# A change to a kernel

A Trainium2 kernel in Tile. Each change is traced through the code before it is run; then its result is given, and at the end why.

## The inputs

From the reference program:

~~~python
kernel_name = 'mk_adj_preln_d2_adj_512_d5d6c1'
def setup_inputs(seed: int = 0):
    np.random.seed(seed)
    _w = jnp.asarray
    def _rec_inputs():
        import jax
        import jax.numpy as jnp
        _gk = jax.random.key(seed)
        x = -0.0002928 + 1 * jax.random.normal(jax.random.fold_in(_gk, 1), (64, 256, 512), jnp.float32)
        _w = (1.0 + jnp.arange(256, dtype=jnp.float32)) ** -0.5
        _w = _w / _w.mean()
        _pij = jnp.clip(0.0625 * _w[:, None] * _w[None, :], 0.0, 1.0)
        _a = jax.random.uniform(jax.random.fold_in(_gk, 2), (256, 256)) < _pij
        _af = _a.astype(jnp.float32)
        adj = _af
        return x, adj
    x, adj = _rec_inputs()
    def _L0_gnn_setup():
        import jax, jax.numpy as jnp
        import numpy as np
        B, N, D, H = (4, 2048, 512, 8)
        HD = D // H
        key = jax.random.key(seed)
        ks = jax.random.split(key, 10)
        x = jax.random.normal(ks[0], (B, N, D), dtype=jnp.float32)
        adj = (jax.random.uniform(ks[1], (N, N)) < 0.1).astype(jnp.float32)
        s = 1.0 / np.sqrt(D)
        Wq = jax.random.normal(ks[2], (D, D), dtype=jnp.float32) * s
        Wk = jax.random.normal(ks[3], (D, D), dtype=jnp.float32) * s
        Wv = jax.random.normal(ks[4], (D, D), dtype=jnp.float32) * s
        Wo = jax.random.normal(ks[5], (D, D), dtype=jnp.float32) * s
        bq = jnp.zeros((D,), jnp.float32)
        bk = jnp.zeros((D,), jnp.float32)
        bv = jnp.zeros((D,), jnp.float32)
        bo = jnp.zeros((D,), jnp.float32)
        return {'x': x, 'adj': adj, 'Wq': Wq, 'bq': bq, 'Wk': Wk, 'bk': bk, 'Wv': Wv, 'bv': bv, 'Wo': Wo, 'bo': bo}
    _L0_gnn_all = _L0_gnn_setup()
    _L0_gnn_in = {k: v for k, v in _L0_gnn_all.items() if k in ('Wq', 'bq', 'Wk', 'bk', 'Wv', 'bv', 'Wo', 'bo', )}
    del _L0_gnn_all
    def _L1_gnn_setup():
        import jax, jax.numpy as jnp
        import numpy as np
        ALPHA = 0.2
        key = jax.random.key(seed)
        k0, k1, k2, k3 = jax.random.split(key, 4)
        B, N, C, F = (64, 1024, 512, 512)
        x = jax.random.normal(k0, (B, N, C), dtype=jnp.float32)
        W = jax.random.normal(k1, (C, F), dtype=jnp.float32) * (1.414 / np.sqrt(C + F))
        a = jax.random.normal(k2, (2 * F, 1), dtype=jnp.float32) * (1.414 / np.sqrt(2 * F + 1))
        beta = jnp.ones((1,), dtype=jnp.float32)
        mask = (jax.random.uniform(k3, (N, N)) < 0.3).astype(jnp.float32)
        return {'x': x, 'W': W, 'a': a, 'beta': beta, 'mask': mask}
    _L1_gnn_all = _L1_gnn_setup()
    _L1_gnn_in = {k: v for k, v in _L1_gnn_all.items() if k in ('W', 'a', 'beta', )}
    del _L1_gnn_all
    return {
        "x": x,
        "adj": adj,
        "L0_gnn_Wq": _L0_gnn_in["Wq"],
        "L0_gnn_bq": _L0_gnn_in["bq"],
        "L0_gnn_Wk": _L0_gnn_in["Wk"],
        "L0_gnn_bk": _L0_gnn_in["bk"],
        "L0_gnn_Wv": _L0_gnn_in["Wv"],
        "L0_gnn_bv": _L0_gnn_in["bv"],
        "L0_gnn_Wo": _L0_gnn_in["Wo"],
        "L0_gnn_bo": _L0_gnn_in["bo"],
        "L1_gnn_W": _L1_gnn_in["W"],
        "L1_gnn_a": _L1_gnn_in["a"],
        "L1_gnn_beta": _L1_gnn_in["beta"],
    }
~~~

## The kernel

This version passes the check below. Lines that stand in the diff are not repeated here, as marked.

~~~python
from contextlib import ExitStack
import concourse.bass as bass
import concourse.tile as tile
from concourse import mybir
from concourse.masks import make_identity
from concourse._compat import with_exitstack
F32 = mybir.dt.float32
I32 = mybir.dt.int32
AF = mybir.ActivationFunctionType
ALU = mybir.AluOpType
AX = mybir.AxisListType
ENG = mybir.EngineType
PSUM = bass.MemoryType.PSUM
P = 128
EPS = 1e-5
ALPHA = 0.2
SAFE = 1.0e30
@with_exitstack
def kernel_body(ctx: ExitStack, tc: tile.TileContext, x, adj, wq, bq, wk, bk, wv, bv, wo, bo, w, a, beta, out):
    nc = tc.nc
    B, N, D = x.shape
    H = 8
    HD = D // H
    HH = HD // 2
# ... lines 25 to 47 stand in the diff
    nc.gpsimd.memset(ones, 1.0)
    mhalf = const.tile([P, NT], F32, name="mhalf")
# ... lines 50 to 91 stand in the diff
        for k in range(NT):
# ... lines 93 to 334 stand in the diff
        nc.vector.tensor_scalar(ok, acc[:, j, :], SAFE, None, ALU.is_le)
        nc.vector.tensor_reduce(bad[:, j:j + 1], ok, AX.X, ALU.min)
    nc.vector.tensor_scalar(bad, bad, -1.0, 1.0, ALU.mult, ALU.add)
    ps = bank("count")
    nc.tensor.matmul(ps[:1, :2], ones[:, :1], bad, start=True, stop=True)
    count = const.tile([1, 1], F32, name="count_f")
    nc.vector.tensor_reduce(count, ps[:1, :2], AX.X, ALU.add)
# ... lines 342 to 370 stand in the diff
                for t in range(NT):
                    nc.scalar.activation(s[:, t, :], s[:, t, :], AF.Exp, bias=nmax[:, t:t + 1],
# ... lines 373 to 396 stand in the diff
def kernel(**inputs):
    import numpy as _np
    import concourse.bacc as _bacc
    import concourse.tile as _tile
    from concourse import mybir as _mybir
    from concourse.bass_utils import run_bass_kernel_spmd as _run
    nc = _bacc.Bacc("TRN2", target_bir_lowering=False, num_devices=1)
    arrays, args = {}, []
    for name in _INS:
        a = _np.ascontiguousarray(inputs[name])
        arrays[f"in_{name}_dram"] = a
        args.append(nc.dram_tensor(f"in_{name}_dram", a.shape, _mybir.dt.from_np(a.dtype), kind="ExternalInput").ap())
    for i, (shape, dtype) in enumerate(_OUTS):
        dt = _mybir.dt.from_np(_np.dtype(dtype))
        args.append(nc.dram_tensor(f"out_{i}_dram", shape, dt, kind="ExternalOutput").ap())
    with _tile.TileContext(nc) as tc:
        kernel_body(tc, *args)
    r = _run(nc, [arrays], core_ids=[0])
    got = tuple(r.results[0][f"out_{i}_dram"] for i in range(len(_OUTS)))
    return got[0]
~~~

## The check

Each version is built for the chip and then run in the instruction-level simulator with its race detector on. The run must end, and the outputs must be finite and agree with the reference within bounds. A version can fail by a data race, a semaphore race, a deadlock, NaN or inf, wrong values, a read of memory that it has not written, or a refusal by the build. The simulator fills memory that was never written with NaN and refuses most reads of bytes that still belong to an earlier tile. Tile gives a tile its slot at its first write; tiles of one tag take their slots in the order in which the code first writes them, while other ready work may be reordered; a deadlock over slots is found when the kernel is built. The race detector takes semaphore waits and drains, with what follows from them, as order. Queue order serves between TensorE's matmuls and transposes, except in the row-tile case below; on another engine it does not order a compute instruction's write after an earlier compute instruction's read, whatever the distance. It also counts as data races, when nothing orders them, two engines on one PSUM bank and 32-partition quadrant, reads included; two matmuls from different row tiles of one tiling mode into one bank and quadrant; and two Pool instructions in which different Q7 cores both read or both write the same 16 partitions, the cores being counted from each operand's start partition. A wait on an engine's compute instruction covers its earlier compute instructions. Most reads of SBUF or PSUM bytes last written under another tensor's name are refused, padding included.

## Change 1, to the kernel above

~~~diff
--- before.py
+++ after.py
@@ -25,23 +25,29 @@
     NT = N // P
     DC = D // P
     QSCALE = 1.0 / 8.0
-    assert HD == 64 and N == 256 and D == 512
+    NP = B // 2
+    assert HD == 64 and N == 256 and D == 512 and B % 2 == 0
     const = ctx.enter_context(tc.tile_pool(name="const", bufs=1))
-    X, XN, HT, QT, KT, V, PT, PP, OT, Y, H2, SC, ATT, ET, ZT, RS = ({} for _ in range(16))
     pools = {}
     def sb(shape, tag, name, bufs=2):
         return pools["sb"].tile(shape, F32, tag=tag, name=name, bufs=bufs)
+    BUFS = {"set": 13, "qk": 9, "v": 4, "pt": 4, "y": 4, "xr": 3, "e": 2, "eT": 2, "m": 2, "c": 2, "u": 4}
+    def blk(tag, name):
+        return sb([P, 2, N], tag, name, BUFS[tag])
     def bank(name):
         return pools["ps"].tile([P, 512], F32, tag="ps", name=name, bufs=8)
-    def load(b, src):
-        X[b] = sb([P, NT, D], "x", f"x_{b}", 4)
-        nc.sync.dma_start(X[b], src)
-    def graph(t, b):
-        return t[b].rearrange("(t p) c -> p t c", p=P)
+    def two(ps):
+        return ps.rearrange("p (j n) -> p j n", j=2)
     main = ExitStack()
     pools["sb"] = main.enter_context(tc.tile_pool(name="sb", bufs=1))
     pools["ps"] = main.enter_context(tc.tile_pool(name="ps", bufs=1, space=PSUM))
-    load(0, graph(x, 0))
+    XT, A, QK, V, PT, PP, OT, XR, Y, H2, SC, ATT, ET = ({} for _ in range(13))
+    def load(p):
+        for g in (2 * p, 2 * p + 1):
+            for t in range(NT):
+                XT[g, t] = sb([P, D], "xt", f"x_{g}_{t}", 4)
+                nc.sync.dma_start(XT[g, t], x[g, t * P:(t + 1) * P, :])
+    load(0)
     ident = const.tile([P, P], F32, name="ident")
     make_identity(nc, ident)
     ones = const.tile([P, P], F32, name="ones")
@@ -50,42 +56,45 @@
     nc.gpsimd.memset(mhalf, -0.5)
     acc = const.tile([P, 2, N], F32, name="acc")
     nc.gpsimd.memset(acc, 0.0)
-    def weight(name, src):
-        t = const.tile([P, DC, D], F32, name=name)
-        nc.sync.dma_start(t, src.rearrange("(c p) f -> p c f", p=P))
-        return t
+    def rows_in_order(src):
+        return src.rearrange("(r c p) f -> r p c f", r=2, c=2)
+    def wo_rows(src):
+        return src.rearrange("(q i s d) f -> q i d s f", q=2, i=4, s=2, d=HH)
+    def weight(name, src, permuted=False):
+        raw = const.tile([P, 3, 2, N], F32, name=f"{name}_b")
+        b12 = blk("set", f"{name}_b12")
+        tt = const.tile([P, 4, 2, N], F32, name=f"{name}_t")
+        for dst, r, f in ((raw[:, 0], 0, 0), (raw[:, 1], 1, 0), (b12, 0, 1), (raw[:, 2], 1, 1)):
+            if permuted:
+                for i in range(4):
+                    nc.sync.dma_start(dst[i * HH:(i + 1) * HH], wo_rows(src)[r, i, :, :, f * N:(f + 1) * N])
+            else:
+                nc.sync.dma_start(dst, rows_in_order(src)[r, :, :, f * N:(f + 1) * N])
+        b11, b21, b22 = (raw[:, i] for i in range(3))
+        t1, t2, t3, t4 = (tt[:, i] for i in range(4))
+        nc.vector.tensor_tensor(t1, b12, b11, ALU.subtract)
+        nc.vector.tensor_tensor(t2, b22, t1, ALU.subtract)
+        nc.vector.tensor_tensor(t3, b12, b22, ALU.subtract)
+        nc.vector.tensor_tensor(t4, b21, t2, ALU.subtract)
+        return {1: b11, 2: b21, 3: b22, 4: t4, 5: t1, 6: t2, 7: t3}, b12
     def column(name, src):
         t = const.tile([P, DC], F32, name=name)
         with nc.allow_non_contiguous_dma(reason="a bias, once"):
             nc.sync.dma_start(t, src.rearrange("(c p) -> p c", p=P))
         return t
-    def row(name, src):
-        t = const.tile([P, src.shape[0]], F32, name=name)
-        nc.sync.dma_start(t, src.partition_broadcast(P))
-        return t
-    wq_sb = weight("wq", wq)
-    wk_sb = weight("wk", wk)
+    WQ, _ = weight("wq", wq)
+    WK, _ = weight("wk", wk)
     bq_sb = column("bq", bq)
     bk_sb = column("bk", bk)
     adj_sb = const.tile([P, NT, N], F32, name="adj_sb")
     nc.sync.dma_start(adj_sb, adj.rearrange("(t p) k -> p t k", p=P))
-    wv_sb = weight("wv", wv)
-    bv_sb = row("bv", bv)
-    bo_sb = row("bo", bo)
-    if B > 1:
-        load(1, graph(x, 1))
-    wo_sb = const.tile([P, DC, D], F32, name="wo")
-    wo_v = wo.rearrange("(q i s d) f -> i d q s f", q=2, i=4, s=2, d=HH)
-    for i in range(4):
-        for q in range(2):
-            nc.sync.dma_start(wo_sb[i * HH:(i + 1) * HH, 2 * q:2 * q + 2, :], wo_v[i, :, q])
-    w_sb = weight("w", w)
-    beta_sb = row("beta", beta)
-    betai = const.tile([P, P], F32, name="betai")
+    WV, _ = weight("wv", wv)
+    betai = const.tile([P, 3 * P], F32, name="betai")
     war = const.tile([P, 2, D], F32, name="war")
     maskT = const.tile([P, NT, N], F32, name="maskT")
+    bo2 = const.tile([P, D], F32, name="bo2")
     def masks():
-        m = sb([P, NT, N], "e", "mask")
+        m = blk("e", "mask")
         nc.vector.tensor_scalar(m, adj_sb, -1.0, 1.0, ALU.mult, ALU.add)
         nc.scalar.activation(m, m, AF.Exp, scale=-1.0e9)
         ps = bank("maskt")
@@ -93,242 +102,397 @@
             for t in range(NT):
                 nc.tensor.transpose(ps[:, k * N + t * P:k * N + (t + 1) * P], m[:, t, k * P:(k + 1) * P], ident)
         nc.vector.tensor_copy(maskT, ps)
+    def along(ps, cols):
+        for c, col in enumerate(cols):
+            dg = sb([P, P], "dg", "dg")
+            nc.gpsimd.tensor_scalar(dg, ident, col, 1.0, ALU.mult, ALU.mult)
+            nc.tensor.matmul(ps[:, c * P:(c + 1) * P], ones, dg, start=True, stop=True)
+    def project_b():
+        WO, b12 = weight("wo", wo, True)
+        nc.sync.dma_start(bo2, bo.partition_broadcast(P))
+        bvc = sb([P, DC], "bvc", "bvc", 1)
+        with nc.allow_non_contiguous_dma(reason="a bias, once"):
+            bv_v = bv.rearrange("(q i s d) -> i d q s", q=2, i=4, s=2, d=HH)
+            for i in range(4):
+                nc.sync.dma_start(bvc[i * HH:(i + 1) * HH].rearrange("p (q s) -> p q s", q=2), bv_v[i])
+        ps = bank("pbo")
+        for c in range(DC):
+            cb = sb([P, P], "dg", f"bvb_{c}")
+            nc.vector.tensor_scalar(cb, ones, bvc[:, c:c + 1], None, ALU.mult)
+            for f in range(2):
+                b = ((WO[1], b12), (WO[2], WO[3]))[c // 2][f]
+                nc.tensor.matmul(ps[:, f * N:(f + 1) * N], cb, b[:, c % 2, :], start=(c == 0 and f == 0),
+                                 stop=(c == DC - 1), skip_group_check=True)
+        nc.vector.tensor_tensor(bo2, bo2, ps, ALU.add)
+        return WO
     def project_a():
-        nc.vector.tensor_scalar(betai, ident, beta_sb, None, ALU.mult)
-        wa = sb([P, DC, 2], "wa", "wa", 1)
+        WW, b12 = weight("w", w)
+        bt = sb([P, 1], "bt", "beta", 1)
+        nc.sync.dma_start(bt, beta.partition_broadcast(P))
+        nc.gpsimd.memset(betai, 0.0)
+        nc.vector.tensor_scalar(betai[:, P:2 * P], ident, bt, None, ALU.mult)
+        wa = sb([P, 2, DC, 2], "wa", "wa", 1)
         for j in range(2):
-            aj = sb([P, D], "o", f"a_{j}")
+            aj = sb([P, D], "xr", f"a_{j}", BUFS["xr"])
             nc.sync.dma_start(aj, a[j * D:(j + 1) * D, 0].partition_broadcast(P))
             for c in range(DC):
-                prod = sb([P, D], "t", f"prod_{j}_{c}")
-                nc.vector.tensor_tensor(prod, w_sb[:, c, :], aj, ALU.mult)
-                nc.vector.tensor_reduce(wa[:, c, j:j + 1], prod, AX.X, ALU.add)
+                for f in range(2):
+                    b = ((WW[1], b12), (WW[2], WW[3]))[c // 2][f]
+                    prod = sb([P, N], "pp", f"prod_{j}_{c}_{f}", 4)
+                    nc.vector.scalar_tensor_tensor(prod, b[:, c % 2, :], 1.0, aj[:, f * N:(f + 1) * N], op0=ALU.mult,
+                                                   op1=ALU.mult, accum_out=wa[:, j, c, f:f + 1])
+        nc.vector.tensor_tensor(wa[:, :, :, 0], wa[:, :, :, 0], wa[:, :, :, 1], ALU.add)
         for j in range(2):
             ps = bank(f"pwa_{j}")
-            for c in range(DC):
-                dg = sb([P, P], "dg", f"dga_{j}_{c}")
-                nc.vector.tensor_scalar(dg, ident, wa[:, c, j:j + 1], None, ALU.mult)
-                nc.tensor.matmul(ps[:, c * P:(c + 1) * P], ones, dg, start=True, stop=True)
+            along(ps, [wa[:, j, c, 0:1] for c in range(DC)])
             nc.vector.tensor_copy(war[:, j, :], ps)
-    def moments(src, name):
+        return WW
+    def moments(tiles, name):
         st = sb([P, NT, 6], "st", f"st_{name}", 3)
         mv = sb([P, NT, 2], "mv", f"mv_{name}", 3)
         rstd = sb([P, NT], "rstd", f"rstd_{name}", 3)
-        for t in range(NT):
-            nc.vector.bn_stats(st[:, t, :], src[:, t, :])
-            nc.vector.bn_aggr(mv[:, t, :], st[:, t, :])
+        nmr = sb([P, NT], "nmr", f"nmr_{name}", 3)
+        for t in range(NT):
+            if isinstance(tiles[t], tuple):
+                st2 = sb([P, 2, 6], "st2", f"st2_{name}_{t}", 4)
+                for f in range(2):
+                    nc.vector.bn_stats(st2[:, f, :], tiles[t][f])
+                nc.vector.bn_aggr(mv[:, t, :], st2)
+            else:
+                nc.vector.bn_stats(st[:, t, :], tiles[t])
+                nc.vector.bn_aggr(mv[:, t, :], st[:, t, :])
         nc.vector.tensor_scalar(rstd, mv[:, :, 1], EPS, None, ALU.add)
         nc.gpsimd.tensor_tensor(rstd, rstd, mhalf, ALU.pow)
-        return mv, rstd
-    def norm(b):
-        mv, rstd = moments(X[b], f"x{b}")
-        XN[b] = sb([P, NT, D], "ln", f"ln_{b}")
-        for t in range(NT):
-            nc.vector.tensor_scalar(XN[b][:, t, :], X[b][:, t, :], mv[:, t, 0:1], rstd[:, t:t + 1],
-                                    ALU.subtract, ALU.mult)
-        nc.gpsimd.tensor_tensor(X[b], X[b], bo_sb.unsqueeze(1).to_broadcast([P, NT, D]), ALU.add)
-    def norm_t(b):
-        xn = XN.pop(b)
-        HT[b] = sb([P, DC, N], "hT", f"hT_{b}")
-        for t in range(NT):
-            ps = bank(f"tr_h_{b}_{t}")
-            for c in range(DC):
-                nc.tensor.transpose(ps[:, c * P:(c + 1) * P], xn[:, t, c * P:(c + 1) * P], ident)
-            dst, src = HT[b][:, :, t * P:(t + 1) * P], ps.rearrange("p (c q) -> p c q", c=DC)
-            if t % 2:
-                nc.scalar.activation(dst, src, AF.Relu)
-            else:
-                nc.vector.tensor_scalar(dst, src, 0.0, None, ALU.max)
-        QT[b] = sb([P, DC, N], "qT", f"qT_{b}")
-        KT[b] = sb([P, DC, N], "kT", f"kT_{b}")
-    def project_qk(b, d):
-        ps = bank(f"qk_{b}_{d}")
-        for j, wj in enumerate((wq_sb, wk_sb)):
-            for c in range(DC):
-                nc.tensor.matmul(ps[:, j * N:(j + 1) * N], wj[:, c, d * P:(d + 1) * P], HT[b][:, c, :],
-                                 start=(c == 0), stop=(c == DC - 1))
-        nc.vector.tensor_scalar(QT[b][:, d, :], ps[:, :N], bq_sb[:, d:d + 1], None, ALU.add)
-        nc.scalar.activation(KT[b][:, d, :], ps[:, N:], AF.Identity, bias=bk_sb[:, d:d + 1])
-    def project_v(b):
-        V[b] = sb([P, NT, D], "v", f"v_{b}")
-        for t in range(NT):
-            ps = bank(f"pv_{b}_{t}")
-            for c in range(DC):
-                nc.tensor.matmul(ps, HT[b][:, c, t * P:(t + 1) * P], wv_sb[:, c, :],
-                                 start=(c == 0), stop=(c == DC - 1))
-            nc.vector.tensor_tensor(V[b][:, t, :], ps, bv_sb, ALU.add)
-        HT.pop(b)
+        nc.vector.scalar_tensor_tensor(nmr, mv[:, :, 0], -1.0, rstd, op0=ALU.mult, op1=ALU.mult)
+        return rstd, nmr
+    def unit(name, mm, put11, put12, put21, put22):
+        st = {}
+        def first():
+            st["a"] = bank(f"{name}_p1")
+            mm(1, st["a"], True)
+            st["u2"] = blk("u", f"{name}_u2")
+            nc.scalar.copy(st["u2"], two(st["a"]))
+        def fourth():
+            st["d"] = bank(f"{name}_p4")
+            mm(4, st["d"], True)
+        def second():
+            mm(2, st["a"], False)
+            put11(st["a"])
+        def sixth():
+            c = bank(f"{name}_p6")
+            mm(6, c, True)
+            nc.vector.tensor_tensor(st["u2"], two(c), st["u2"], ALU.add)
+        def seventh():
+            c = bank(f"{name}_p7")
+            mm(7, c, True)
+            st["u3"] = blk("u", f"{name}_u3")
+            nc.vector.tensor_tensor(st["u3"], two(c), st["u2"], ALU.add)
+        def fifth():
+            st["b"] = bank(f"{name}_p5")
+            mm(5, st["b"], True)
+            put22(st["b"], st["u3"])
+            put21(st["d"], st["u3"])
+        def third():
+            mm(3, st["b"], False)
+            put12(st["b"], st["u2"])
+        return [first, fourth, second, sixth, seventh, fifth, third]
+    def combine(s, a21=None, a22=None):
+        v, sub, add = nc.vector, ALU.subtract, ALU.add
+        for i, kind in ((7, "s3"), (5, "s1"), (6, "s2"), (3, "s4")):
+            s[i] = blk("set", f"{kind}_{s['name']}")
+        a21(s[7], sub, s[1])
+        a22(s[5], add, s["a21"])
+        v.tensor_tensor(s[6], s[5], s[1], sub)
+        v.tensor_tensor(s[3], s[2], s[6], sub)
+    def norm(p):
+        for g in (2 * p, 2 * p + 1):
+            rstd, nmr = moments([XT[g, t] for t in range(NT)], f"x{g}")
+            for t in range(NT):
+                nc.scalar.activation(XT[g, t], XT[g, t], AF.Identity, bias=nmr[:, t:t + 1], scale=rstd[:, t:t + 1])
+    def norm_t(p):
+        s = A["h", p] = {"name": f"h{p}"}
+        pss = {}
+        for gi in range(2):
+            g = 2 * p + gi
+            for half in range(2):
+                ps = pss[gi, half] = bank(f"tr_{g}_{half}")
+                for c in range(2):
+                    for t in range(NT):
+                        f0 = (2 * half + c) * P
+                        nc.tensor.transpose(ps[:, c * N + t * P:c * N + (t + 1) * P], XT[g, t][:, f0:f0 + P], ident)
+                dst = blk("set", f"h_{g}_{half}")
+                nc.scalar.activation(dst, two(ps), AF.Relu)
+                s[(1, 2, "a21", 4)[2 * gi + half]] = dst
+        def relu_of(ps):
+            return lambda dst, op, other: nc.vector.scalar_tensor_tensor(dst, two(ps), 0.0, other, op0=ALU.max, op1=op)
+        combine(s, relu_of(pss[1, 0]), relu_of(pss[1, 1]))
+        for g in (2 * p, 2 * p + 1):
+            for t in range(NT):
+                XT.pop((g, t))
+    def unit_qk(p, ft):
+        s = A["h", p]
+        def mm(i, ps, start):
+            for j, wj in enumerate((WQ, WK)):
+                for c in range(2):
+                    nc.tensor.matmul(ps[:, j * N:(j + 1) * N], wj[i][:, c, ft * P:(ft + 1) * P], s[i][:, c, :],
+                                     start=(start and j == 0 and c == 0), stop=(c == 1), skip_group_check=True)
+        def new(gi, fh):
+            d = 2 * fh + ft
+            QK[2 * p + gi, d] = blk("qk", f"qk_{2 * p + gi}_{d}")
+            return QK[2 * p + gi, d], (bq_sb[:, d:d + 1], bk_sb[:, d:d + 1])
+        def put11(ps):
+            dst, bias = new(0, 0)
+            for j in range(2):
+                nc.scalar.activation(dst[:, j, :], ps[:, j * N:(j + 1) * N], AF.Identity, bias=bias[j])
+        def put(gi, fh):
+            def do(ps, u):
+                dst, bias = new(gi, fh)
+                for j in range(2):
+                    nc.vector.scalar_tensor_tensor(dst[:, j, :], ps[:, j * N:(j + 1) * N], bias[j], u[:, j, :],
+                                                   op0=ALU.add, op1=ALU.add)
+            return do
+        return unit(f"qk_{p}_{ft}", mm, put11, put(0, 1), put(1, 0), put(1, 1))
+    def nodes_mm(s, wj):
+        def mm(i, ps, start):
+            for t in range(NT):
+                for c in range(2):
+                    nc.tensor.matmul(ps[:, t * N:(t + 1) * N], s[i][:, c, t * P:(t + 1) * P], wj[i][:, c, :],
+                                     start=(start and t == 0 and c == 0), stop=(c == 1), skip_group_check=True)
+        return mm
+    def unit_v(p):
+        def new(gi, fh):
+            V[2 * p + gi, fh] = blk("v", f"v_{2 * p + gi}_{fh}")
+            return V[2 * p + gi, fh]
+        def put(gi, fh):
+            return lambda ps, u: nc.vector.tensor_tensor(new(gi, fh), two(ps), u, ALU.add)
+        return unit(f"v_{p}", nodes_mm(A["h", p], WV), lambda ps: nc.scalar.copy(new(0, 0), two(ps)),
+                    put(0, 1), put(1, 0), put(1, 1))
     def scores(b, q):
         pss = [bank(f"sc_{b}_{q}_{i}") for i in range(4)]
         for pair in range(2):
+            qk = QK[b, 2 * q + pair]
             for k in range(NT):
                 for h in range(2):
                     hs = slice(h * HD, (h + 1) * HD)
-                    nc.tensor.matmul(pss[2 * pair + h][:, k * N:(k + 1) * N],
-                                     KT[b][hs, 2 * q + pair, k * P:(k + 1) * P], QT[b][hs, 2 * q + pair, :],
-                                     start=True, stop=True)
+                    nc.tensor.matmul(pss[2 * pair + h][:, k * N:(k + 1) * N], qk[hs, 1, k * P:(k + 1) * P],
+                                     qk[hs, 0, :], start=True, stop=True)
         for i in range(4):
-            pt = PT[b, q, i] = sb([P, NT, N], "pt", f"pt_{b}_{q}_{i}", 8)
-            nc.scalar.activation(pt, pss[i], AF.Exp, scale=QSCALE)
+            pt = PT[b, q, i] = blk("pt", f"pt_{b}_{q}_{i}")
+            nc.scalar.activation(pt, two(pss[i]), AF.Exp, scale=QSCALE)
             nc.gpsimd.tensor_tensor(pt, pt, maskT, ALU.mult)
-            pp = PP[b, q, i] = sb([P, N], "pp", f"pp_{b}_{q}_{i}", 8)
+            pp = PP[b, q, i] = sb([P, N], "pp", f"pp_{b}_{q}_{i}", 4)
             nc.gpsimd.tensor_tensor(pp, pt[:, 0, :], pt[:, 1, :], ALU.add)
-    def weigh(b, q, pts, name):
+        for pair in range(2):
+            QK.pop((b, 2 * q + pair))
+    def weigh(v, pts, name):
         ps = bank(f"av_{name}")
         for s in range(2):
             for k in range(NT):
                 for i in range(4):
-                    c0 = (4 * q + i) * HD + s * HH
-                    nc.tensor.matmul(ps[i * HH:(i + 1) * HH, s * N:(s + 1) * N], V[b][:, k, c0:c0 + HH],
+                    c0 = i * HD + s * HH
+                    nc.tensor.matmul(ps[i * HH:(i + 1) * HH, s * N:(s + 1) * N], v[:, k, c0:c0 + HH],
                                      pts[i][:, k, :], start=(k == 0), stop=(k == NT - 1))
         return ps
     def values(b, q):
-        if q == 0:
-            OT[b] = sb([P, DC, N], "oT", f"oT_{b}", 3)
-        ps = weigh(b, q, [PT.pop((b, q, i)) for i in range(4)], f"{b}_{q}")
+        ps = weigh(V.pop((b, q)), [PT.pop((b, q, i)) for i in range(4)], f"{b}_{q}")
         sums = bank(f"sm_{b}_{q}")
         for i in range(4):
             nc.tensor.matmul(sums[i * HH:(i + 1) * HH, :N], ones[:, :HH], PP.pop((b, q, i)), start=True, stop=True)
         rec = sb([P, N], "rec", f"rec_{b}_{q}")
         nc.vector.reciprocal(rec, sums[:, :N])
-        nc.vector.tensor_tensor(acc[:, 0, :], acc[:, 0, :], sums[:, :N], ALU.add)
+        nc.vector.tensor_tensor(acc[:, 0, :], sums[:, :N], acc[:, 0, :], ALU.add)
         nc.gpsimd.tensor_tensor(acc[:, 1, :], acc[:, 1, :], rec, ALU.add)
-        nc.vector.tensor_tensor(OT[b][:, 2 * q:2 * q + 2, :], ps.rearrange("p (s n) -> p s n", s=2),
-                                rec.unsqueeze(1).to_broadcast([P, 2, N]), ALU.mult)
-    def project_o(b):
-        Y[b] = sb([P, NT, D], "y", f"y_{b}", 3)
-        for t in range(NT):
-            ps = bank(f"po_{b}_{t}")
-            for c in range(DC):
-                nc.tensor.matmul(ps, OT[b][:, c, t * P:(t + 1) * P], wo_sb[:, c, :],
-                                 start=(c == 0), stop=(c == DC - 1))
-            nc.vector.tensor_tensor(Y[b][:, t, :], ps, X[b][:, t, :], ALU.add)
-        for d in (OT, X, QT, KT, V):
-            d.pop(b)
-    def gat_nodes(b):
-        mv, rstd = moments(Y[b], f"y{b}")
-        nmr = sb([P, NT], "nmr", f"nmr_{b}", 3)
-        nc.vector.scalar_tensor_tensor(nmr, mv[:, :, 0], -1.0, rstd, op0=ALU.mult, op1=ALU.mult)
-        h2 = H2[b] = sb([P, NT, D], "h2", f"h2_{b}", 3)
-        sc = SC[b] = sb([P, NT, 2], "s12", f"s12_{b}", 3)
-        for t in range(NT):
-            nc.scalar.activation(h2[:, t, :], Y[b][:, t, :], AF.Relu, bias=nmr[:, t:t + 1], scale=rstd[:, t:t + 1])
+        OT[b, q] = blk("set", f"oT_{b}_{q}")
+        nc.vector.tensor_tensor(OT[b, q], two(ps), rec.unsqueeze(1).to_broadcast([P, 2, N]), ALU.mult)
+    def combine_o(p):
+        s = A["o", p] = {"name": f"o{p}"}
+        for i, key in ((1, (0, 0)), (2, (0, 1)), ("a21", (1, 0)), (4, (1, 1))):
+            s[i] = OT.pop((2 * p + key[0], key[1]))
+        def of(src):
+            return lambda dst, op, other: nc.gpsimd.tensor_tensor(dst, src, other, op)
+        combine(s, of(s["a21"]), of(s[4]))
+    def residual(p, gi, fh):
+        g = 2 * p + gi
+        r = XR[g, fh] = blk("xr", f"xr_{g}_{fh}")
+        nc.sync.dma_start(r, x[g].rearrange("(t p) c -> p t c", p=P)[:, :, fh * N:(fh + 1) * N])
+        nc.gpsimd.tensor_tensor(r, r, bo2[:, fh * N:(fh + 1) * N].unsqueeze(1).to_broadcast([P, 2, N]), ALU.add)
+    def unit_o(p):
+        def new(gi, fh):
+            g = 2 * p + gi
+            Y[g, fh] = blk("y", f"y_{g}_{fh}")
+            return Y[g, fh], XR.pop((g, fh))
+        def put11(ps):
+            y, r = new(0, 0)
+            nc.vector.tensor_tensor(y, two(ps), r, ALU.add)
+        def put22(ps, u):
+            y, r = new(1, 1)
+            nc.vector.tensor_tensor(y, two(ps), u, ALU.add)
+            nc.vector.tensor_tensor(y, y, r, ALU.add)
+        def put(gi, fh):
+            def do(ps, u):
+                y, r = new(gi, fh)
+                nc.vector.tensor_tensor(two(ps), two(ps), u, ALU.add)
+                nc.vector.tensor_tensor(y, two(ps), r, ALU.add)
+            return do
+        return unit(f"o_{p}", nodes_mm(A.pop(("o", p)), WO), put11, put(0, 1), put(1, 0), put22)
+    def gat_nodes(g):
+        rstd, nmr = moments([(Y[g, 0][:, t, :], Y[g, 1][:, t, :]) for t in range(NT)], f"y{g}")
+        h2 = H2[g] = sb([P, NT, D], "h2", f"h2_{g}")
+        sc = SC[g] = sb([P, NT, 2], "s12", f"s12_{g}", 3)
+        for t in range(NT):
+            for f in range(2):
+                nc.scalar.activation(h2[:, t, f * N:(f + 1) * N], Y[g, f][:, t, :], AF.Relu, bias=nmr[:, t:t + 1],
+                                     scale=rstd[:, t:t + 1])
             for j in range(2):
-                pr = sb([P, D], "t", f"pr_{b}_{t}_{j}")
+                pr = sb([P, D], "m", f"pr_{g}_{t}_{j}", BUFS["m"])
                 nc.vector.scalar_tensor_tensor(pr, h2[:, t, :], 1.0, war[:, j, :], op0=ALU.mult, op1=ALU.mult,
                                                accum_out=sc[:, t, j:j + 1])
-    def gat_scores(b):
-        sc = SC.pop(b)
-        ps = bank(f"pe_{b}")
-        for t in range(NT):
-            dg = sb([P, P], "dg", f"dg_{b}_{t}")
-            nc.gpsimd.tensor_scalar(dg, ident, sc[:, t, 1:2], 1.0, ALU.mult, ALU.mult)
-            nc.tensor.matmul(ps[:, t * P:(t + 1) * P], ones, dg, start=True, stop=True)
-        raw = sb([P, NT, N], "raw", f"raw_{b}")
-        for t in range(NT):
-            nc.scalar.activation(raw[:, t, :], ps[:, :N], AF.Identity, bias=sc[:, t, 0:1])
-        e = ATT[b] = sb([P, NT, N], "e", f"e_{b}")
-        nc.vector.scalar_tensor_tensor(e, raw, ALPHA, raw, op0=ALU.mult, op1=ALU.max)
+    def gat_scores(g):
+        sc = SC.pop(g)
+        ps = bank(f"pe_{g}")
+        along(ps, [sc[:, t, 1:2] for t in range(NT)])
+        e = ATT[g] = blk("e", f"e_{g}")
+        for t in range(NT):
+            nc.scalar.activation(e[:, t, :], ps[:, :N], AF.Identity, bias=sc[:, t, 0:1])
+        nc.vector.scalar_tensor_tensor(e, e, ALPHA, e, op0=ALU.mult, op1=ALU.max)
         nc.vector.tensor_tensor(e, e, adj_sb, ALU.mult)
-        nmax = sb([P, NT], "gmax", f"gmax_{b}", 3)
-        ssum = sb([P, NT], "gsum", f"gsum_{b}", 3)
+        nmax = sb([P, NT], "gmax", f"gmax_{g}", 3)
+        ssum = sb([P, NT], "gsum", f"gsum_{g}", 3)
         nc.vector.tensor_reduce(nmax, e, AX.X, ALU.max, negate=True)
         for t in range(NT):
             nc.scalar.activation(e[:, t, :], e[:, t, :], AF.Exp, bias=nmax[:, t:t + 1],
                                  accum_out=ssum[:, t:t + 1])
-        for t in range(NT):
-            blk = e[:, t, t * P:(t + 1) * P]
-            nc.vector.scalar_tensor_tensor(blk, betai, ssum[:, t:t + 1], blk, op0=ALU.mult, op1=ALU.add)
-        RS[b] = sb([P, 2, NT], "rs", f"rs_{b}", 3)
-        nc.vector.reciprocal(RS[b][:, 0, :], ssum)
-        nc.vector.tensor_scalar(RS[b][:, 1, :], RS[b][:, 0, :], -1.0, None, ALU.mult)
-    def transposed(e, dst, name):
-        ps = bank(f"at_{name}")
+        nc.vector.reciprocal(ssum, ssum)
+        for t in range(NT):
+            nc.vector.scalar_tensor_tensor(e[:, t, :], e[:, t, :], ssum[:, t:t + 1],
+                                           betai[:, (1 - t) * P:(3 - t) * P], op0=ALU.mult, op1=ALU.add)
+    def gat_t(g):
+        e = ATT.pop(g)
+        ET[g] = blk("eT", f"eT_{g}")
+        ps = bank(f"at_{g}")
         for k in range(NT):
             for t in range(NT):
-                nc.tensor.transpose(ps[:, k * N + t * P:k * N + (t + 1) * P], e(t)[:, k * P:(k + 1) * P], ident)
-        nc.vector.tensor_copy(dst, ps)
-    def gat_t(b):
-        e = ATT.pop(b)
-        ET[b] = sb([P, NT, N], "eT", f"eT_{b}")
-        transposed(lambda t: e[:, t, :], ET[b], f"g{b}")
-    def gat_z(b):
-        h2, eT = H2.pop(b), ET.pop(b)
-        ZT[b] = sb([P, DC, N], "zT", f"zT_{b}")
-        for f2 in range(DC // 2):
-            ps = bank(f"pz_{b}_{f2}")
-            for f in range(2):
-                fs = slice((2 * f2 + f) * P, (2 * f2 + f + 1) * P)
-                for k in range(NT):
-                    nc.tensor.matmul(ps[:, f * N:(f + 1) * N], h2[:, k, fs], eT[:, k, :],
-                                     start=(k == 0), stop=(k == NT - 1))
-            dst = ZT[b][:, 2 * f2:2 * f2 + 2, :]
-            if f2 % 2:
-                nc.vector.tensor_copy(dst, ps)
-            else:
-                nc.scalar.copy(dst, ps)
-    def gat_out(b, dst):
-        zT, y, rs = ZT.pop(b), Y.pop(b), RS.pop(b)
-        for t in range(NT):
-            ps = bank(f"pg_{b}_{t}")
-            for c in range(DC):
-                nc.tensor.matmul(ps, zT[:, c, t * P:(t + 1) * P], w_sb[:, c, :],
-                                 start=(c == 0), stop=(c == DC - 1))
-            m = sb([P, D], "t", f"m_{b}_{t}")
-            nc.scalar.activation(m, ps, AF.Relu, scale=rs[:, 1, t:t + 1])
-            g = sb([P, D], "g", f"g_{b}_{t}")
-            nc.scalar.activation(g, ps, AF.Relu, scale=rs[:, 0, t:t + 1])
+                nc.tensor.transpose(ps[:, k * N + t * P:k * N + (t + 1) * P], e[:, t, k * P:(k + 1) * P], ident)
+        nc.vector.tensor_copy(ET[g], two(ps))
+    def gat_z(p):
+        s = A["z", p] = {"name": f"z{p}"}
+        pss = {}
+        for gi in range(2):
+            g = 2 * p + gi
+            h2, eT = H2.pop(g), ET.pop(g)
+            for half in range(2):
+                ps = pss[gi, half] = bank(f"pz_{g}_{half}")
+                for f in range(2):
+                    fs = slice((2 * half + f) * P, (2 * half + f + 1) * P)
+                    for k in range(NT):
+                        nc.tensor.matmul(ps[:, f * N:(f + 1) * N], h2[:, k, fs], eT[:, k, :],
+                                         start=(k == 0), stop=(k == NT - 1))
+                dst = blk("set", f"z_{g}_{half}")
+                nc.scalar.copy(dst, two(ps))
+                s[(1, 2, "a21", 4)[2 * gi + half]] = dst
+        def of(ps):
+            return lambda dst, op, other: nc.vector.tensor_tensor(dst, two(ps), other, op)
+        combine(s, of(pss[1, 0]), of(pss[1, 1]))
+    def unit_w(p):
+        def elu(src, gi, fh):
+            g = 2 * p + gi
+            m = blk("m", f"m_{g}_{fh}")
+            nc.scalar.activation(m, src, AF.Relu, scale=-1.0)
             nc.scalar.activation(m, m, AF.Exp, scale=-1.0)
-            o = sb([P, D], "o", f"o_{b}_{t}")
-            nc.vector.scalar_tensor_tensor(o, m, -1.0, y[:, t, :], op0=ALU.add, op1=ALU.add)
-            nc.vector.tensor_tensor(o, o, g, ALU.add)
-            nc.sync.dma_start(dst[:, t, :], o)
+            nc.vector.scalar_tensor_tensor(m, m, -1.0, Y.pop((g, fh)), op0=ALU.add, op1=ALU.add)
+            o = blk("c", f"o_{g}_{fh}")
+            nc.vector.scalar_tensor_tensor(o, src, 0.0, m, op0=ALU.max, op1=ALU.add)
+            nc.sync.dma_start(out[g].rearrange("(t p) c -> p t c", p=P)[:, :, fh * N:(fh + 1) * N], o)
+        def put22(ps, u):
+            c = blk("c", f"c22_{p}")
+            nc.vector.tensor_tensor(c, two(ps), u, ALU.add)
+            elu(c, 1, 1)
+        def put(gi, fh):
+            def do(ps, u):
+                nc.vector.tensor_tensor(two(ps), two(ps), u, ALU.add)
+                elu(two(ps), gi, fh)
+            return do
+        return unit(f"w_{p}", nodes_mm(A.pop(("z", p)), WW), lambda ps: elu(two(ps), 0, 0), put(0, 1), put(1, 0),
+                    put22)
+    def run(steps):
+        for step in steps:
+            step()
     with tc.manual_schedule(engines={ENG.PE}):
         norm(0)
         norm_t(0)
-        for d in range(DC):
-            project_qk(0, d)
+        ua, ub = unit_qk(0, 0), unit_qk(0, 1)
+        run(ua[:6])
+        run(ub[:1])
+        run(ua[6:])
+        run(ub[1:6])
         masks()
-        project_v(0)
-        if B > 1:
+        uv = unit_v(0)
+        run(uv[:1])
+        run(ub[6:])
+        run(uv[1:6])
+        WO = project_b()
+        run(uv[6:])
+        A.pop(("h", 0))
+        if NP > 1:
+            load(1)
             norm(1)
-        for b in range(B + 2):
-            now, nxt, prev, last = b < B, b + 1 < B, 0 <= b - 1 < B, 0 <= b - 2 < B
+        WW = None
+        for p in range(NP + 2):
+            now, nxt, prev, last = p < NP, p + 1 < NP, 0 <= p - 1 < NP, 0 <= p - 2 < NP
+            g0, g1 = 2 * p, 2 * p + 1
             if now:
-                scores(b, 0)
-            if last:
-                gat_t(b - 2)
+                scores(g0, 0)
+            if prev:
+                combine_o(p - 1)
+                residual(p - 1, 0, 0)
+                residual(p - 1, 1, 1)
+                residual(p - 1, 1, 0)
+            uw = unit_w(p - 2) if last else []
+            run(uw[:6])
+            if now:
+                values(g0, 0)
+                scores(g0, 1)
+            run(uw[6:])
+            uo = unit_o(p - 1) if prev else []
+            run(uo[:6])
+            if prev:
+                residual(p - 1, 0, 1)
             if nxt:
-                if b + 2 < B:
-                    load(b + 2, graph(x, b + 2))
-                norm_t(b + 1)
-            if last:
-                gat_z(b - 2)
-            if nxt:
-                project_qk(b + 1, 0)
+                norm_t(p + 1)
             if now:
-                values(b, 0)
-                scores(b, 1)
-            if last:
-                gat_out(b - 2, graph(out, b - 2))
+                values(g0, 1)
+                scores(g1, 0)
+            run(uo[6:])
             if prev:
-                project_o(b - 1)
-                gat_nodes(b - 1)
-            if nxt:
-                project_qk(b + 1, 1)
+                gat_nodes(g0 - 2)
+                gat_nodes(g1 - 2)
+            ua, ub, uv = (unit_qk(p + 1, 0), unit_qk(p + 1, 1), unit_v(p + 1)) if nxt else ([], [], [])
+            run(ua[:6])
             if now:
-                values(b, 1)
-            if nxt:
-                project_qk(b + 1, 2)
-                project_qk(b + 1, 3)
-            if b == 0:
-                project_a()
+                values(g1, 0)
+                scores(g1, 1)
+            if p == 0:
+                WW = project_a()
+            run(ua[6:])
             if prev:
-                gat_scores(b - 1)
-            if nxt:
-                project_v(b + 1)
-                if b + 2 < B:
-                    norm(b + 2)
+                gat_scores(g0 - 2)
+                gat_scores(g1 - 2)
+            if p + 2 < NP:
+                load(p + 2)
+            run(ub[:6])
+            if prev:
+                gat_t(g0 - 2)
+                gat_t(g1 - 2)
+            if now:
+                values(g1, 1)
+            run(ub[6:])
+            run(uv[:6])
+            if p + 2 < NP:
+                norm(p + 2)
+            if prev:
+                gat_z(p - 1)
+            run(uv[6:])
+            A.pop(("h", p + 1), None)
     bad = sb([P, 2], "bad", "bad", 1)
     for j in range(2):
         ok = sb([P, N], "rec", f"ok_{j}")
@@ -342,29 +506,45 @@
     flag = const.tile([1, 1], I32, name="flag")
     nc.vector.tensor_copy(flag, count)
     main.close()
-    def general(src, dst):
-        b = "f"
-        load(b, src)
-        norm(b)
-        norm_t(b)
-        for d in range(DC):
-            project_qk(b, d)
-        project_v(b)
-        mask = sb([P, NT, N], "mask", "fmask", 1)
-        nc.vector.tensor_scalar(mask, adj_sb, -1.0, 1.0, ALU.mult, ALU.add)
-        nc.vector.tensor_scalar(mask, mask, -1.0e9, None, ALU.mult)
-        OT[b] = sb([P, DC, N], "oT", f"oT_{b}", 1)
+    def general(src, dst, W, mask):
+        xt = sb([P, NT, D], "x", "fx", 1)
+        nc.sync.dma_start(xt, src)
+        xn = sb([P, NT, D], "xn", "fxn", 1)
+        rstd, nmr = moments([xt[:, t, :] for t in range(NT)], "fx")
+        for t in range(NT):
+            nc.scalar.activation(xn[:, t, :], xt[:, t, :], AF.Identity, bias=nmr[:, t:t + 1], scale=rstd[:, t:t + 1])
+        hT = sb([P, DC, N], "hT", "fhT", 1)
+        for t in range(NT):
+            ps = bank(f"ftr_{t}")
+            for c in range(DC):
+                nc.tensor.transpose(ps[:, c * P:(c + 1) * P], xn[:, t, c * P:(c + 1) * P], ident)
+            nc.scalar.activation(hT[:, :, t * P:(t + 1) * P], ps.rearrange("p (c q) -> p c q", c=DC), AF.Relu)
+        qk = []
+        for j, bias in enumerate((bq_sb, bk_sb)):
+            qk.append(sb([P, DC, N], f"qk{j}", f"fqk{j}", 1))
+            for d in range(DC):
+                ps = bank(f"fqk_{j}_{d}")
+                for c in range(DC):
+                    nc.tensor.matmul(ps[:, :N], W[j][:, c, d * P:(d + 1) * P], hT[:, c, :], start=(c == 0),
+                                     stop=(c == DC - 1))
+                nc.scalar.activation(qk[j][:, d, :], ps[:, :N], AF.Identity, bias=bias[:, d:d + 1])
+        v = sb([P, NT, D], "v", "fv", 1)
+        for t in range(NT):
+            ps = bank(f"fv_{t}")
+            for c in range(DC):
+                nc.tensor.matmul(ps, hT[:, c, t * P:(t + 1) * P], W[2][:, c, :], start=(c == 0), stop=(c == DC - 1))
+            nc.scalar.copy(v[:, t, :], ps)
+        oT = sb([P, DC, N], "oT", "foT", 1)
         for q in range(2):
             pts = []
             for i in range(4):
                 hs = slice((i % 2) * HD, (i % 2 + 1) * HD)
                 ps = bank(f"fsc_{q}_{i}")
                 for t in range(NT):
-                    nc.tensor.matmul(ps[:, t * N:(t + 1) * N], QT[b][hs, 2 * q + i // 2, t * P:(t + 1) * P],
-                                     KT[b][hs, 2 * q + i // 2, :], start=True, stop=True)
+                    nc.tensor.matmul(ps[:, t * N:(t + 1) * N], qk[0][hs, 2 * q + i // 2, t * P:(t + 1) * P],
+                                     qk[1][hs, 2 * q + i // 2, :], start=True, stop=True)
                 s = sb([P, NT, N], "s", f"fs_{q}_{i}", 2)
-                nc.vector.scalar_tensor_tensor(s.rearrange("p t k -> p (t k)"), ps, QSCALE,
-                                               mask.rearrange("p t k -> p (t k)"), op0=ALU.mult, op1=ALU.add)
+                nc.vector.scalar_tensor_tensor(s, two(ps), QSCALE, mask, op0=ALU.mult, op1=ALU.add)
                 nmax = sb([P, NT], "nmax", f"fnmax_{q}_{i}", 2)
                 ssum = sb([P, NT], "ssum", f"fssum_{q}_{i}", 2)
                 nc.vector.tensor_reduce(nmax, s, AX.X, ALU.max, negate=True)
@@ -373,24 +553,69 @@
                                          accum_out=ssum[:, t:t + 1])
                 nc.vector.reciprocal(ssum, ssum)
                 nc.vector.tensor_tensor(s, s, ssum.unsqueeze(2).to_broadcast([P, NT, N]), ALU.mult)
-                pts.append(sb([P, NT, N], "pt", f"fpt_{q}_{i}", 8))
-                transposed(lambda t: s[:, t, :], pts[i], f"f{q}_{i}")
-            ps = weigh(b, q, pts, f"f{q}")
-            nc.vector.tensor_copy(OT[b][:, 2 * q:2 * q + 2, :], ps.rearrange("p (s n) -> p s n", s=2))
-        project_o(b)
-        gat_nodes(b)
-        gat_scores(b)
-        gat_t(b)
-        gat_z(b)
-        gat_out(b, dst)
+                pts.append(sb([P, NT, N], "pt", f"fpt_{q}_{i}", 4))
+                ps = bank(f"fat_{q}_{i}")
+                for k in range(NT):
+                    for t in range(NT):
+                        nc.tensor.transpose(ps[:, k * N + t * P:k * N + (t + 1) * P], s[:, t, k * P:(k + 1) * P],
+                                            ident)
+                nc.vector.tensor_copy(pts[i], two(ps))
+            ps = weigh(v[:, :, q * N:(q + 1) * N], pts, f"f{q}")
+            nc.vector.tensor_copy(oT[:, 2 * q:2 * q + 2, :], two(ps))
+        nc.gpsimd.tensor_tensor(xt, xt, bo2.unsqueeze(1).to_broadcast([P, NT, D]), ALU.add)
+        for f in range(2):
+            Y["f", f] = sb([P, NT, N], f"y{f}", f"fy{f}", 1)
+            for t in range(NT):
+                ps = bank(f"fo_{t}_{f}")
+                for c in range(DC):
+                    nc.tensor.matmul(ps[:, :N], oT[:, c, t * P:(t + 1) * P], W[3][:, c, f * N:(f + 1) * N],
+                                     start=(c == 0), stop=(c == DC - 1))
+                nc.vector.tensor_tensor(Y["f", f][:, t, :], ps[:, :N], xt[:, t, f * N:(f + 1) * N], ALU.add)
+        gat_nodes("f")
+        gat_scores("f")
+        gat_t("f")
+        h2, eT = H2.pop("f"), ET.pop("f")
+        zT = sb([P, DC, N], "zT", "fzT", 1)
+        for f in range(DC):
+            ps = bank(f"fz_{f}")
+            for k in range(NT):
+                nc.tensor.matmul(ps[:, :N], h2[:, k, f * P:(f + 1) * P], eT[:, k, :], start=(k == 0),
+                                 stop=(k == NT - 1))
+            nc.scalar.copy(zT[:, f, :], ps[:, :N])
+        for t in range(NT):
+            ps = bank(f"fg_{t}")
+            for c in range(DC):
+                nc.tensor.matmul(ps, zT[:, c, t * P:(t + 1) * P], W[4][:, c, :], start=(c == 0), stop=(c == DC - 1))
+            m = sb([P, D], "m", f"fm_{t}", 2)
+            nc.scalar.activation(m, ps, AF.Relu, scale=-1.0)
+            nc.scalar.activation(m, m, AF.Exp, scale=-1.0)
+            o = sb([P, D], "o", f"fo_{t}", 2)
+            nc.vector.tensor_scalar(o, ps, 0.0, -1.0, ALU.max, ALU.add)
+            nc.vector.tensor_tensor(o, o, m, ALU.add)
+            for f in range(2):
+                nc.vector.tensor_tensor(o[:, f * N:(f + 1) * N], o[:, f * N:(f + 1) * N], Y["f", f][:, t, :], ALU.add)
+            nc.sync.dma_start(dst[:, t, :], o)
     again = nc.values_load(flag, min_val=0, max_val=2 * P)
     with tc.If(again > 0):
         with ExitStack() as st:
             pools["sb"] = st.enter_context(tc.tile_pool(name="fsb", bufs=1))
             pools["ps"] = st.enter_context(tc.tile_pool(name="fps", bufs=1, space=PSUM))
+            W = []
+            for j, src in enumerate((wq, wk, wv, wo, w)):
+                t = sb([P, DC, D], f"w{j}", f"fw{j}", 1)
+                if j == 3:
+                    for i in range(4):
+                        for q in range(2):
+                            nc.sync.dma_start(t[i * HH:(i + 1) * HH, 2 * q:2 * q + 2, :], wo_rows(src)[q, i])
+                else:
+                    nc.sync.dma_start(t, src.rearrange("(c p) f -> p c f", p=P))
+                W.append(t)
+            mask = sb([P, NT, N], "mask", "fmask", 1)
+            nc.vector.tensor_scalar(mask, adj_sb, -1.0, 1.0, ALU.mult, ALU.add)
+            nc.vector.tensor_scalar(mask, mask, -1.0e9, None, ALU.mult)
             with tc.For_i(0, B, 1) as i:
                 general(x[bass.ds(i, 1)].rearrange("o (t p) c -> p (o t) c", p=P),
-                        out[bass.ds(i, 1)].rearrange("o (t p) c -> p (o t) c", p=P))
+                        out[bass.ds(i, 1)].rearrange("o (t p) c -> p (o t) c", p=P), W, mask)
 _INS = ['x', 'adj', 'L0_gnn_Wq', 'L0_gnn_bq', 'L0_gnn_Wk', 'L0_gnn_bk', 'L0_gnn_Wv', 'L0_gnn_bv',
         'L0_gnn_Wo', 'L0_gnn_bo', 'L1_gnn_W', 'L1_gnn_a', 'L1_gnn_beta']
 _OUTS = [((64, 256, 512), 'float32')]
~~~

### Trace

1. Hunks in order.
 - Setup: `NP = B // 2` = 32 pairs; a `BUFS` table for tags `set`, `qk`, `v`, `pt`, `y`, `xr`, `e`, `eT`, `m`, `c`, `u`; `load` fills four `xt` tiles.
 - Weights: `raw` and `tt` in const, `b12` under `set`; `betai` becomes 3P wide; new `bo2`.
 - `along`, `project_b` (bank `pbo`), `project_a` (tags `bt`, `wa`, `xr`, `pp`, `dg`; banks `pwa_j`).
 - `moments` gains `nmr` and `st2`; `unit` and `combine` give a seven-product scheme.
 - `norm`, `norm_t`, `unit_qk`, `unit_v`, `combine_o`, `residual`, `unit_o` now work per pair; the `gat_*` functions and `unit_w` are rewritten.
 - The main loop runs 34 trips under `tc.manual_schedule(engines={ENG.PE})`.
 - The fallback `general` reloads the weights in its own pools.

2. Algebra. `combine` gives s7 = A21-A11, s5 = A21+A22, s6 = s5-A11, s3 = A12-s6. The weights give t1 = B12-B11, t2 = B22-t1, t3 = B12-B22, t4 = B21-t2. Product 7 carries two sign flips and product 4 carries one. `u2` = P1+P6 and `u3` = u2+P7. `put22` takes P5+u3, `put21` takes the negated P4 plus u3, and `put12` takes P5+P3+u2. These are the four blocks of the product, so the values agree.

3. PSUM flags. `start=(start and j == 0 and c == 0)` clears the whole bank once. Does the second half, columns 256-511, accumulate onto stale data? The Trainium skill (PSUM page) says `first_mm` clears bits over the whole 2 KiB bank in the written quadrants, and a later matmul overwrites where the bit is clear. The second half is therefore overwritten first and then accumulated. `mm(2, st["a"], False)` adds onto P1 after `u2` has been copied out. In `put12` of `unit_o`, the VectorE writes into PSUM come after the last matmul of that bank. That closes the flags.

4. Space, in bytes per partition. Const: weights 5 x 14336 = 71680; ident and ones 1024; acc, adj_sb, maskT and bo2 8192; betai 1536; war 4096; small tiles about 160. Sum 86688. Pool sb: set 26624, qk 18432, v, pt, y and u 32768, xt 8192, h2 8192, xr 6144, e, eT, m and c 16384, pp 4096, rec 2048, dg 1024, small tags about 1184. Sum 125088. The total is 211776 against about 208 KiB, with small tiles padded to 32 bytes. It fits by about 1.2 KB; a coarser padding of small tiles could tip it, which the printed lines do not settle.

5. Tag `set`, 13 slots, in a middle trip. At the start, z of pair p-2 holds 7 and OT of p-1 holds 4, 11 in all. `combine_o` takes s7 and s5 (13). `a21` then frees one for s6, and s3 waits for a product of `uw`. TensorE runs `uw[:6]` before `uo`, so that wait ends. At `gat_z` the live tiles are s3 of h (1) and OT of p (4), plus 8 new, exactly 13. In trip 0, `norm_t(1)` and the `b12` of `w` stay below this. No cycle.

6. Tags `qk` (9), `v` (4), `pt` (4). `ua[:6]` adds three qk tiles while g1's d = 2, 3 are live, giving 5. The total before the next pair is 8. `unit_v(p + 1)` starts after `values(g1, 1)` has popped the last V. Each `values` precedes the next `scores` in TensorE order, so four pt slots turn over. These close.

7. PSUM banks: a pending unit holds one bank, `norm_t` or `gat_z` four, `scores` four, `values` two. Eight suffice, since every evacuation needs only slots that are free by then.

8. Tag `pp`, 4 slots. `scores` writes `PP[b, q, i] = sb([P, N], "pp", ..., 4)`, four tiles. `values` frees them with the matmul that reads `PP.pop((b, q, i))`. The new `project_a` writes `prod = sb([P, N], "pp", f"prod_{j}_{c}_{f}", 4)`, 16 tiles of the same tag in the same pool. Who holds the slots when prod_0_0_0 is first written?

9. Trip p = 0 in code order: `values(g1, 0)` frees the four pp tiles of (1, 0). `scores(g1, 1)` writes pp_1_1_0 to pp_1_1_3 and fills all four slots. Then comes `WW = project_a()`. The reader of pp_1_1_i is the `sums` matmul in `values(g1, 1)`, which stands later, after `run(ub[:6])`.

10. Can a prod be written before the four PP tiles? Tiles of one tag are first written in code order, so prod_0_0_0 comes after pp_1_1_3 and needs one of the four released.

11. Can TensorE pass `project_a` without the prods? `along(ps, [wa[:, j, c, 0:1] ...])` issues matmuls whose `dg` is built from `wa`. `wa` is filled only by the `accum_out` of the prod instructions and the add after them. TensorE is under `manual_schedule`, so the pwa_0 matmuls stand in its queue ahead of the `sums` matmuls of `values(g1, 1)`.

12. The loop is: prod_0_0_0 waits for a pp slot; the slot waits for the sums matmul of (1, 1); that matmul stands behind the pwa_0 matmuls on TensorE; those wait for `dg`, for `wa`, for prod_0_0_0. In the earlier code the scratch product had tag `t`, which no pending TensorE reader held. No other holder of `pp` can free a slot.

13. Remaining places. `aj` uses `xr`, whose first residual comes in trip 1; `dg` has two slots turned over by matmuls in order. `betai[:, (1 - t) * P:(3 - t) * P]` gives identity, zero for t = 0 and zero, identity for t = 1, all written by the memset and the scaled diagonal. In the fallback, `gat_nodes("f")` finds `Y["f", f]` written. Nothing here comes sooner.

14. Weighing. The cycle over `pp` in trip 0 holds on every schedule that keeps TensorE in program order, and it is met when the kernel is built. The thin space margin is only a possibility. The forecast is a deadlock over slots.

Verdict before the run: it deadlocks (chance of passing: 5 in 100).

### Result

The version deadlocked.

~~~text
DeadlockException: Deadlock detected!
Tile xr_1_1_1006 (needed by I-1007, InstDMACopy from kernel.py::317) is waiting for a slot of tag 'xr' of pool 'sb' (bufs=3); all of that tag's slots are held by a_0_733, a_1_751, xr_0_0_1003.
Tile x_6_0_1428 (needed by I-1429, InstDMACopy from kernel.py::49) is waiting for a slot of tag 'xt' of pool 'sb' (bufs=4); all of that tag's slots are held by x_4_0_805, x_4_1_807, x_5_0_809, x_5_1_811.
Tile prod_0_0_0_735 (needed by I-736, InstTensorScalarPtr from kernel.py::142) is waiting for a slot of tag 'pp' of pool 'sb' (bufs=4); all of that tag's slots are held by pp_1_1_0_700, pp_1_1_1_705, pp_1_1_2_710, pp_1_1_3_715.
If the tiles on a line above must be live at the same time, raise bufs= for their tag or give some of them another tag.
  line 637, in kernel: with _tile.TileContext(nc) as tc:
~~~

## Trying a fix

Step 12 found this cycle: prod_0_0_0_735 waits for a `pp` slot while pp_1_1_0_700 to pp_1_1_3_715 hold all four. The `xr` line follows, since a_0_733 and a_1_751 wait for the prods. Tag `m` has no holder with a pending TensorE reader then.

~~~diff
--- before.py
+++ after.py
@@ -139,5 +139,5 @@
                 for f in range(2):
                     b = ((WW[1], b12), (WW[2], WW[3]))[c // 2][f]
-                    prod = sb([P, N], "pp", f"prod_{j}_{c}_{f}", 4)
+                    prod = sb([P, N], "m", f"prod_{j}_{c}_{f}", BUFS["m"])
                     nc.vector.scalar_tensor_tensor(prod, b[:, c % 2, :], 1.0, aj[:, f * N:(f + 1) * N], op0=ALU.mult,
                                                    op1=ALU.mult, accum_out=wa[:, j, c, f:f + 1])
~~~

The 16 prods come before every other `m` tile of the pool, and each is released by its own VectorE instruction, so two slots suffice. The 1024-byte product fits the 2048-byte slot of `m`, which adds no space. With `wa` filled, TensorE reaches the `sums` matmuls. Remaining risks are the narrow space margin of about 1.2 KB and a later deadlock over `set` or a PSUM bank that this one hid; the counts argue against both. Chance of passing: 83 in 100.

The patched version was refused by the build.

~~~text
ValueError: Unable to balance aps with more than 3 dims for APs bvc_363 and in_L0_gnn_bv_dram with shapes [32, 4, 1, 1] and [32, 2, 2, 1]; aps [[4, 32], [1, 4], [1, 1], [1, 1]] and [[1, 32], [256, 2], [32, 2], [1, 1]]
  Generated at kernel.py:117
  line 637, in kernel: with _tile.TileContext(nc) as tc:
~~~

### A second try, on top of the first

The run shows no deadlock message any more: the build now refuses another line, which the first fault likely hid. The message names bvc_363 against the bias `bv` in DRAM. In `project_b` one transfer per `i` copies [32, 2, 2]. On the tile, q and s merge into one run, [1, 4]; in DRAM their steps are 256 and 32 and cannot merge. Splitting the tile to match gives partition, q and s, and the trailing [1, 1] makes four dims where three are allowed. A repair must drop one dim. One transfer per `q` leaves [32, 2] plus the unit dim, the form that `column` already uses. The other new strided loads end in contiguous runs and keep three dims.

~~~diff
--- before.py
+++ after.py
@@ -115,5 +115,6 @@
             bv_v = bv.rearrange("(q i s d) -> i d q s", q=2, i=4, s=2, d=HH)
             for i in range(4):
-                nc.sync.dma_start(bvc[i * HH:(i + 1) * HH].rearrange("p (q s) -> p q s", q=2), bv_v[i])
+                for q in range(2):
+                    nc.sync.dma_start(bvc[i * HH:(i + 1) * HH, 2 * q:2 * q + 2], bv_v[i, :, q])
         ps = bank("pbo")
         for c in range(DC):
~~~

Eight transfers of [32, 2] fill the same 32 x 4 block for each `i`: column 2q + s takes element 256q + 64i + 32s + d, the order that `bvb_{c}` and the `wo` rows need. Every byte of `bvc` is written, and no tile or space is added. What remains is a fault that the refusal still hides, in the build, the race detector or the values; the counts recounted so far show none, so passing is likelier than not. Chance of passing: 80 in 100.

The patched version passed the check.

The run confirms both patches together: the first patched run shows the slot deadlock gone, and this one shows that the split load builds. The patched version was not run on a chip. The patch cures both faults and keeps the change. Calling `project_a()` before `scores(g1, 1)` is another place to mend, untried. "Eight transfers of [32, 2] fill the same 32 x 4 block for each `i`": there are two for each `i`, eight in all.

## Why change 1 failed

Three rules decide the first fault: a tile takes a slot at its first write and tiles of one tag are first written in code order, as the check states, and `manual_schedule` keeps TensorE in the written order. Scratch that an earlier TensorE instruction depends on must therefore not need a slot that only a later TensorE instruction can release.

The second fault is a rule of the build that its message states: a transfer is balanced over at most three dims. Before the change `bv` was loaded by `row`, a plain broadcast with no q and s steps.

On a chip. The build stops while the instructions are being ordered, so no program exists and nothing reaches a chip.

The trace in hindsight. The trace foresaw the failure, and by the real cause; steps 8 to 12 decided it. It did not foresee the refused bias load in `project_b`, which showed once the deadlock was gone. The space sum of step 4 recounts to 86688 + 125088 = 211776 bytes, about 1,200 below the limit of about 208 KiB. Its doubt about coarser padding is settled by the patched version, which keeps every pool size, since `m` already had two 2048-byte slots. The bank and slot counts in steps 5 to 7 are likewise left standing by that pass. Step 13 looked at `aj` in `xr` alone; its hold on two of three slots is a consequence of the same stall.

To carry over. When scratch tiles are given an existing tag in a kernel with a fixed TensorE order, list who holds that tag at the point of the call. If they fill all its slots, each is released only by a matmul placed later, and an earlier matmul depends on the scratch, the slots deadlock. Count the dims of each new strided transfer too, once both sides are split to match and with the unit dim of a non-contiguous run.
